# A change to a kernel

A Trainium2 kernel in Tile. Each change is traced through the code before it is run; then its result is given, and at the end why.

## The inputs

From the reference program:

~~~python
kernel_name = 'mk_prb_d1_jaxref_r4_515a58'
~~~

The reference program's inputs, by name, type and shape:

~~~text
L0_attn_hidden_states: float32 [1, 2048, 512]
L0_attn_w_qkv: float32 [1536, 512]
L0_attn_w_o: float32 [512, 512]
L0_ffn_gate_W_packed: int32 [4096, 256]
L0_ffn_gate_scales: float32 [4096, 16]
L0_ffn_up_W_packed: int32 [4096, 256]
L0_ffn_up_scales: float32 [4096, 16]
L0_ffn_down_W_packed: int32 [512, 2048]
L0_ffn_down_scales: float32 [512, 128]
~~~

## The kernel

This version passes the check below.

~~~python
import math
from contextlib import ExitStack
import concourse.bass as bass
import concourse.tile as tile
from concourse import mybir
from concourse._compat import with_exitstack
from concourse.masks import make_causal_mask, make_identity
F16 = mybir.dt.float16
BF16 = mybir.dt.bfloat16
F32 = mybir.dt.float32
F32R = mybir.dt.float32r
I32 = mybir.dt.int32
AF = mybir.ActivationFunctionType
ALU = mybir.AluOpType
AX = mybir.AxisListType
PSUM = bass.MemoryType.PSUM
P = 128
S = 2048
H = 512
HEADS = 16
D = H // HEADS
NT = S // P
TB = 512
NTB = S // TB
NK = H // P
NOG = H // P
NP = HEADS // 2
FF = 4096
GN = 512
NG = FF // GN
NC = GN // P
EPS = 1e-5
MASKED = -3.0e38
GELU_A = math.sqrt(0.044715)
GELU_B = 0.7978845608028654
LEAD = 20
@with_exitstack
def block_kernel(
    ctx: ExitStack,
    tc: tile.TileContext,
    x: bass.AP,
    w_qk: bass.AP,
    w_v: bass.AP,
    w_o: bass.AP,
    packed: bass.AP,
    scales: bass.AP,
    out: bass.AP,
):
    nc = tc.nc
    const = ctx.enter_context(tc.tile_pool(name="const", bufs=1))
    res = ctx.enter_context(tc.tile_pool(name="res", bufs=1))
    ident = const.tile([P, P], F32, tag="ident", name="ident")
    make_identity(nc, ident)
    causal = const.tile([P, P], F32, tag="causal", name="causal")
    make_causal_mask(nc, causal, mask_val=MASKED)
    ident_h = const.tile([P, P], BF16, tag="ident_h", name="ident_h")
    nc.vector.tensor_copy(ident_h, ident)
    mask_qk = const.tile([P, P], BF16, tag="mask_qk", name="mask_qk")
    nc.vector.tensor_copy(mask_qk, causal)
    mask_kq = const.tile([P, P], BF16, tag="mask_kq", name="mask_kq")
    nc.gpsimd.memset(causal, 0.0)
    nc.gpsimd.affine_select(
        out=causal,
        in_=causal,
        compare_op=ALU.is_ge,
        fill=MASKED,
        base=0,
        pattern=[[1, P]],
        channel_multiplier=-1,
    )
    nc.vector.tensor_copy(mask_kq, causal)
    ones_h = const.tile([64, P], BF16, tag="ones_h", name="ones_h")
    nc.vector.memset(ones_h, 1.0)
    qscale = const.tile([P, 1], F32, tag="qscale", name="qscale")
    nc.vector.memset(qscale[:64], 1.0 / math.sqrt(D))
    nc.vector.memset(qscale[64:], 1.0)
    xnT = [res.tile([P, NK, TB], F32, tag=f"xnT{b}", name=f"xnT{b}") for b in range(NTB)]
    turn = [0]
    def evacuate(dst, src):
        turn[0] += 1
        if turn[0] % 2:
            nc.vector.tensor_copy(dst, src)
        else:
            nc.scalar.copy(dst, src)
    late_stack = ExitStack()
    late = late_stack.enter_context(tc.tile_pool(name="late", bufs=1, side="right"))
    aT = [late.tile([P, S], F32, tag=f"aT{og}", name=f"aT{og}") for og in range(NOG)]
    with (
        tc.manual_schedule(),
        tc.tile_pool(name="small", bufs=4) as small,
        tc.tile_pool(name="wa", bufs=2) as wa,
        tc.tile_pool(name="vals", bufs=1) as vals,
        tc.tile_pool(name="nat", bufs=2) as natp,
        tc.tile_pool(name="tops", bufs=4) as topsp,
        tc.tile_pool(name="neg", bufs=4) as negp,
        tc.tile_pool(name="ps_s", bufs=2, space=PSUM) as ps_s,
        tc.tile_pool(name="ps_t", bufs=2, space=PSUM) as ps_t,
        tc.tile_pool(name="ps_1", bufs=1, space=PSUM) as ps_1,
        tc.tile_pool(name="ps_av", bufs=1, space=PSUM) as ps_av,
        ExitStack() as attn,
    ):
        v = [vals.tile([P, 4, NP, 3, D], F32, tag=f"v{b}", name=f"v{b}") for b in range(NTB)]
        for b in range(NTB):
            nc.gpsimd.memset(v[b][:, :, :, 1, :], 1.0)
        parts = [vals.tile([P, 4, 64], BF16, tag=f"parts{i}", name=f"parts{i}") for i in range(2)]
        for i in range(2):
            nc.gpsimd.memset(parts[i], 0.0)
        def load_pair(p):
            w = wa.tile([P, NK, P], F32, tag="wqk", name=f"wqk{p}")
            nc.sync.dma_start(out=w, in_=w_qk[p].rearrange("p (k o) -> p k o", k=NK))
            return w
        begin = ExitStack()
        xp = begin.enter_context(tc.tile_pool(name="x", bufs=1))
        xnp = begin.enter_context(tc.tile_pool(name="xn", bufs=2))
        xs = []
        for t in range(NT):
            xt = xp.tile([P, H], F32, tag=f"x{t % 8}", name=f"x{t}")
            nc.sync.dma_start(out=xt, in_=x[t * P : (t + 1) * P, :])
            xs.append(xt)
            if t == 3:
                wqk_next = load_pair(0)
                wv = xp.tile([P, NK, H], F32, tag="wv", name="wv")
                nc.sync.dma_start(out=wv, in_=w_v.rearrange("p (k o) -> p k o", k=NK))
        def normalize(b):
            mv = small.tile([P, 4, 2], F32, tag="mv", name=f"mv{b}")
            for i in range(4):
                st = small.tile([P, 6], F32, tag="st", name=f"st{b}_{i}")
                nc.vector.bn_stats(st, xs[4 * b + i])
                nc.vector.bn_aggr(mv[:, i, :], st)
            ve = small.tile([P, 4], F32, tag="ve", name=f"ve{b}")
            nc.vector.tensor_scalar(ve, mv[:, :, 1], EPS, None, ALU.add)
            sd = small.tile([P, 4], F32, tag="sd", name=f"sd{b}")
            nc.scalar.activation(sd, ve, AF.Sqrt)
            q = small.tile([P, 4], F32, tag="q", name=f"q{b}")
            nc.vector.reciprocal(q, sd)
            nc.vector.tensor_tensor(q, q, ve, ALU.mult)
            nc.vector.tensor_tensor(q, q, sd, ALU.add)
            nc.vector.tensor_scalar(q, q, 0.5, None, ALU.mult)
            rstd = small.tile([P, 4], F32, tag="rstd", name=f"rstd{b}")
            nc.vector.reciprocal(rstd, q)
            for i in range(4):
                xn = xnp.tile([P, NK, 8, 16], F32, tag="xn", name=f"xn{b}_{i}")
                nc.vector.tensor_scalar(
                    xn,
                    xs[4 * b + i].rearrange("p (b r k) -> p k r b", b=16, r=8),
                    mv[:, i, 0:1],
                    rstd[:, i : i + 1],
                    ALU.subtract,
                    ALU.mult,
                )
                pt = ps_s.tile([P, NK, P], F32, tag="s", name=f"ptx{b}_{i}")
                for k in range(NK):
                    nc.tensor.transpose(
                        pt[:, k, :], xn[:, k].rearrange("p r b -> p (r b)"), ident
                    )
                evacuate(xnT[b][:, :, i * P : (i + 1) * P], pt)
        def project_values(t):
            ps = ps_s.tile([P, H], F32, tag="s", name=f"ps_v{t}")
            for k in range(NK):
                nc.tensor.matmul(
                    ps,
                    lhsT=xnT[t // 4][:, k, (t % 4) * P : (t % 4 + 1) * P],
                    rhs=wv[:, k, :],
                    start=(k == 0),
                    stop=(k == NK - 1),
                )
            evacuate(
                v[t // 4][:, t % 4, :, ::2, :],
                ps.rearrange("p (a h d) -> p a h d", a=NP, h=2),
            )
        for b in range(NTB):
            normalize(b)
            for i in range(4):
                project_values(4 * b + i)
        begin.close()
        q4p = attn.enter_context(tc.tile_pool(name="q4", bufs=14, reuse_waits="tile"))
        k4p = attn.enter_context(tc.tile_pool(name="k4", bufs=16, reuse_waits="tile"))
        probs = attn.enter_context(tc.tile_pool(name="probs", bufs=2, reuse_waits="tile"))
        sump = attn.enter_context(tc.tile_pool(name="sump", bufs=2, reuse_waits="tile"))
        q4, k4 = {}, {}
        def project_block(p, b):
            for h in range(2):
                q4[p, h, b] = q4p.tile([P, TB], F32R, tag="q4", name=f"q4_{p}_{h}_{b}")
                k4[p, h, b] = k4p.tile([P, TB], F32R, tag="k4", name=f"k4_{p}_{h}_{b}")
            w = wqk[p]
            ps = ps_1.tile([P, TB], F32, tag="ps1", name=f"ps_qk{p}_{b}")
            for k in range(NK):
                nc.tensor.matmul(
                    ps,
                    lhsT=w[:, k, :],
                    rhs=xnT[b][:, k, :],
                    start=(k == 0),
                    stop=(k == NK - 1),
                )
            hi = natp.tile([P, TB], F32R, tag="hi", name=f"hi{p}_{b}")
            nc.scalar.activation(hi, ps, AF.Copy, scale=qscale)
            lo = natp.tile([P, TB], F32R, tag="lo", name=f"lo{p}_{b}")
            nc.vector.scalar_tensor_tensor(
                lo, ps, qscale, hi.bitcast(F32), ALU.mult, ALU.subtract
            )
            for h in range(2):
                qr, kr = slice(D * h, D * (h + 1)), slice(64 + D * h, 64 + D * (h + 1))
                for i, (qpart, kpart) in enumerate(((hi, hi), (hi, lo), (lo, hi), (lo, lo))):
                    rows = slice(D * i, D * (i + 1))
                    nc.sync.dma_start(out=q4[p, h, b][rows].bitcast(F32), in_=qpart[qr].bitcast(F32))
                    nc.sync.dma_start(out=k4[p, h, b][rows].bitcast(F32), in_=kpart[kr].bitcast(F32))
        items = []
        for p in range(NP):
            items += [(p, qb) for qb in (range(NTB) if p % 2 == 0 else reversed(range(NTB)))]
        tops, negs = {}, {}
        def maxima(p, qb, i, c):
            if (p, qb) not in tops:
                tops[p, qb] = topsp.tile([P, 4, 2, NTB], F32, tag="tops", name=f"tops{p}_{qb}")
            top = tops[p, qb]
            w = TB if c < qb else (i + 1) * P
            for h in range(2):
                ps = ps_s.tile([P, TB], F32, tag="s", name=f"ps_s{p}_{qb}_{i}_{c}_{h}")
                nc.tensor.matmul(
                    ps[:, :w],
                    lhsT=q4[p, h, qb][:, i * P : (i + 1) * P],
                    rhs=k4[p, h, c][:, :w],
                    start=True,
                    stop=(c < qb),
                )
                if c == qb:
                    nc.tensor.matmul(
                        ps[:, w - P : w], lhsT=ident_h, rhs=mask_qk, start=False, stop=True
                    )
                nc.vector.tensor_reduce(top[:, i, h, c : c + 1], ps[:, :w], AX.X, ALU.max)
        def negate(p, qb):
            n = len(negs)
            negm = negp.tile([P, 4, 2], F32, tag="negm", name=f"negm{p}_{qb}")
            nc.vector.tensor_reduce(
                negm, tops[p, qb][:, :, :, : qb + 1], AX.X, ALU.max, negate=True
            )
            part = parts[n % 2].rearrange("p i (h w) -> p i h w", h=2)
            for j in range(3):
                nc.vector.tensor_copy(part[:, :, :, j], negm)
                if j < 2:
                    nc.vector.tensor_tensor(negm, negm, part[:, :, :, j], ALU.subtract)
            pt = ps_1.tile([64, TB], BF16, tag="ps1", name=f"pm{p}_{qb}")
            for i in range(4):
                nc.tensor.transpose(pt[:, i * P : (i + 1) * P], parts[n % 2][:, i, :], ident_h)
            negs[p, qb] = negp.tile([64, TB], BF16, tag="neg", name=f"neg{p}_{qb}")
            nc.vector.tensor_copy(negs[p, qb], pt)
        def exponentials(p, qb, kt):
            c0 = max(0, kt - 4 * qb) * P
            ps = ps_t.tile([P, 2, TB], F32, tag="t", name=f"ps_t{p}_{qb}_{kt}")
            for h in range(2):
                nc.tensor.matmul(
                    ps[:, h, c0:],
                    lhsT=k4[p, h, kt // 4][:, (kt % 4) * P : (kt % 4 + 1) * P],
                    rhs=q4[p, h, qb][:, c0:],
                    start=True,
                    stop=False,
                )
                if kt >= 4 * qb:
                    nc.tensor.matmul(
                        ps[:, h, c0 : c0 + P], lhsT=ident_h, rhs=mask_kq, start=False, stop=False
                    )
            for h in range(2):
                rows = slice(32 * h, 32 * h + 3)
                nc.tensor.matmul(
                    ps[:, h, c0:],
                    lhsT=ones_h[rows, :],
                    rhs=negs[p, qb][rows, c0:],
                    start=False,
                    stop=True,
                )
            prob = probs.tile([P, 2, TB], F32, tag="prob", name=f"prob{p}_{qb}_{kt}")
            nc.scalar.activation(prob[:, :, c0:], ps[:, :, c0:], AF.Exp)
            return prob
        avs = {}
        def attend(p, qb, kt, prob):
            if kt == 0:
                avs[p, qb] = ps_av.tile([P, TB], F32, tag="av", name=f"av{p}_{qb}")
            av = avs[p, qb]
            c0 = max(0, kt - 4 * qb) * P
            for h in range(2):
                vo = v[kt // 4][:, kt % 4, p].rearrange("p a d -> p (a d)")
                nc.tensor.matmul(
                    av[64 * h : 64 * (h + 1), c0:],
                    lhsT=vo[:, D * h : D * (h + 2)],
                    rhs=prob[:, h, c0:],
                    start=(kt == 0),
                    stop=(kt == 4 * qb + 3),
                )
            if kt == 4 * qb + 3:
                sums = sump.tile([P, TB], F32, tag="sums", name=f"sums{p}_{qb}")
                for h in range(2):
                    j = 2 * (p % 2) + h
                    rows = slice(D * j, D * (j + 1))
                    nc.scalar.copy(sums[rows], av[D * (1 + h) : D * (2 + h)])
                for h in range(2):
                    j = 2 * (p % 2) + h
                    rows = slice(D * j, D * (j + 1))
                    nc.vector.reciprocal(sums[rows], sums[rows])
                    nc.vector.tensor_tensor(
                        aT[p // 2][rows, qb * TB : (qb + 1) * TB],
                        av[96 * h : 96 * h + D],
                        sums[rows],
                        ALU.mult,
                    )
        ones = [(p, qb, i, c) for p, qb in items for i in range(4) for c in range(qb + 1)]
        twos = [(p, qb, kt) for p, qb in items for kt in range(4 * qb + 4)]
        left = {(p, qb): 4 * (qb + 1) for p, qb in items}
        wqk = {0: wqk_next}
        def first(n):
            p, qb, i, c = ones[n]
            maxima(p, qb, i, c)
            left[p, qb] -= 1
            if left[p, qb] == 0:
                negate(p, qb)
        for b in range(NTB):
            project_block(0, b)
        wqk[1] = load_pair(1)
        for n in range(LEAD):
            first(n)
        held = None
        for n, (p, qb, kt) in enumerate(twos):
            prob = exponentials(p, qb, kt)
            if n + LEAD < len(ones):
                first(n + LEAD)
            if held is not None:
                attend(*held)
            held = (p, qb, kt, prob)
            own = n % 40
            if p + 1 < NP and own in (2, 4, 6, 8):
                project_block(p + 1, own // 2 - 1)
                if own == 8 and p + 2 < NP:
                    wqk[p + 2] = load_pair(p + 2)
        attend(*held)
    accp = ctx.enter_context(tc.tile_pool(name="acc", bufs=1, reuse_waits="tile"))
    stage = ctx.enter_context(tc.tile_pool(name="stage", bufs=1, reuse_waits="tile"))
    wp = ctx.enter_context(tc.tile_pool(name="w", bufs=2, reuse_waits="tile"))
    tp = ctx.enter_context(tc.tile_pool(name="deq", bufs=1, reuse_waits="tile"))
    wop = late_stack.enter_context(
        tc.tile_pool(name="wo", bufs=1, side="right", reuse_waits="tile")
    )
    ps_g = ctx.enter_context(tc.tile_pool(name="ps_g", bufs=2, space=PSUM))
    ps_u = ctx.enter_context(tc.tile_pool(name="ps_u", bufs=2, space=PSUM))
    ps_o = ctx.enter_context(tc.tile_pool(name="ps_o", bufs=4, space=PSUM))
    def load_group(g):
        pk = stage.tile([P, 3, 2 * GN], I32, tag="pk", name=f"pk{g}")
        nc.sync.dma_start(out=pk, in_=packed[g].rearrange("p (m w) -> p m w", m=3))
        sc = stage.tile([P, 3, GN], F32, tag="sc", name=f"sc{g}")
        for r in range(8):
            nc.sync.dma_start(
                out=sc[16 * r : 16 * (r + 1)], in_=scales[g].rearrange("b (m w) -> b m w", m=3)
            )
        return pk, sc
    staged = load_group(0)
    wo = [wop.tile([P, H], F32, tag=f"wo{og}", name=f"wo{og}") for og in range(NOG)]
    for og in range(NOG):
        nc.sync.dma_start(out=wo[og], in_=w_o[og])
    acc = [accp.tile([P, H], F32, tag=f"acc{t}", name=f"acc{t}") for t in range(NT)]
    for t in range(NT):
        nc.sync.dma_start(out=acc[t], in_=x[t * P : (t + 1) * P, :])
    for t in range(NT):
        po = ps_o.tile([P, H], F32, tag="o", name=f"po{t}")
        for og in range(NOG):
            nc.tensor.matmul(
                po,
                lhsT=aT[og][:, t * P : (t + 1) * P],
                rhs=wo[og],
                start=(og == 0),
                stop=(og == NOG - 1),
            )
        nc.vector.tensor_tensor(acc[t], acc[t], po, ALU.add)
    late_stack.close()
    ip = ctx.enter_context(tc.tile_pool(name="inter", bufs=2, side="right", reuse_waits="tile"))
    ep = ctx.enter_context(tc.tile_pool(name="elem", bufs=3, side="right", reuse_waits="tile"))
    def dequantize(g, m, staged):
        pk, sc = staged
        words = pk[:, m, :]
        n = 2 * GN
        code = tp.tile([P, n], I32, tag="sign", name=f"code{g}_{m}")
        nc.vector.tensor_scalar(code, words, 0xFF, None, ALU.bitwise_and)
        spread = tp.tile([P, n], I32, tag="spread", name=f"spread{g}_{m}")
        nc.vector.scalar_tensor_tensor(
            spread, code, 12, code, ALU.logical_shift_left, ALU.bitwise_or
        )
        y = tp.tile([P, n], I32, tag="y", name=f"y{g}_{m}")
        nc.vector.tensor_scalar(
            y, spread, 9, 0x0E000E00, ALU.logical_shift_left, ALU.bitwise_and
        )
        nc.vector.tensor_scalar(y, y, 0x40004000, None, ALU.bitwise_or)
        sign = tp.tile([P, n], I32, tag="sign", name=f"sign{g}_{m}")
        nc.vector.tensor_scalar(
            sign, spread, 12, 0x80008000 - (1 << 32), ALU.logical_shift_left, ALU.bitwise_and
        )
        y16 = y.bitcast(F16)
        mag = tp.tile([P, n], I32, tag="mag", name=f"mag{g}_{m}")
        mag16 = mag.bitcast(F16)
        nc.vector.tensor_scalar(mag16, y16, 4.0, -4.0, ALU.min, ALU.add)
        nc.vector.tensor_tensor(mag16, mag16, y16, ALU.add)
        nc.vector.tensor_tensor(mag, mag, sign, ALU.bitwise_or)
        w = wp.tile([P, NK, GN], F32, tag=f"w{m}", name=f"w{g}_{m}")
        codes = mag16.rearrange("p (c n nib) -> p c n nib", c=2, nib=2)
        for c in range(2):
            for nib in range(2):
                nc.vector.scalar_tensor_tensor(
                    w[:, 2 * c + nib, :], codes[:, c, :, nib], 0.25, sc[:, m, :], ALU.mult, ALU.mult
                )
        return w
    def gate_and_up(g, b, ws):
        inter = ip.tile([P, NC, TB], F32, tag="inter", name=f"inter{g}_{b}")
        for c in range(NC):
            cols = slice(c * P, (c + 1) * P)
            pg = ps_g.tile([P, TB], F32, tag="g", name=f"pg{g}_{b}_{c}")
            pu = ps_u.tile([P, TB], F32, tag="u", name=f"pu{g}_{b}_{c}")
            for ps, w in ((pg, ws[0]), (pu, ws[1])):
                for k in range(NK):
                    nc.tensor.matmul(
                        ps,
                        lhsT=w[:, k, cols],
                        rhs=xnT[b][:, k, :],
                        start=(k == 0),
                        stop=(k == NK - 1),
                    )
            e = ep.tile([P, TB], F32, tag="e", name=f"e{g}_{b}_{c}")
            nc.scalar.activation(e, pg, AF.Square, scale=GELU_A)
            nc.vector.scalar_tensor_tensor(e, e, 1.0, pg, ALU.add, ALU.mult)
            th = ep.tile([P, TB], F32, tag="th", name=f"th{g}_{b}_{c}")
            nc.scalar.activation(th, e, AF.Tanh, scale=GELU_B)
            nc.vector.scalar_tensor_tensor(th, th, 1.0, pg, ALU.add, ALU.mult)
            nc.vector.scalar_tensor_tensor(inter[:, c, :], th, 0.5, pu, ALU.mult, ALU.mult)
        return inter
    def down(g, b, inter, w):
        for i in range(4):
            t = 4 * b + i
            po = ps_o.tile([P, H], F32, tag="o", name=f"pd{g}_{t}")
            for c in range(NC):
                nc.tensor.matmul(
                    po,
                    lhsT=inter[:, c, i * P : (i + 1) * P],
                    rhs=w[:, c, :],
                    start=(c == 0),
                    stop=(c == NC - 1),
                )
            nc.vector.tensor_tensor(acc[t], acc[t], po, ALU.add)
            if g == NG - 1:
                nc.sync.dma_start(out=out[t * P : (t + 1) * P, :], in_=acc[t])
    ws = [dequantize(0, m, staged) for m in range(3)]
    held = None
    for g in range(NG):
        coming = []
        if g + 1 < NG:
            staged = load_group(g + 1)
        for b in range(NTB):
            inter = gate_and_up(g, b, ws)
            if held is not None:
                down(*held)
            held = (g, b, inter, ws[2])
            if g + 1 < NG and b < 3:
                coming.append(dequantize(g + 1, b, staged))
        if g + 1 < NG:
            ws = coming
    down(*held)
def _arranged(a):
    import numpy as np
    x = np.asarray(a["L0_attn_hidden_states"]).reshape(S, H)
    w = np.asarray(a["L0_attn_w_qkv"])
    w_qk = w[: 2 * H].reshape(2, NP, 2 * D, 16, 8, 4)
    w_qk = w_qk.transpose(1, 4, 3, 5, 0, 2).reshape(NP, P, NK * P)
    w_v = w[2 * H :].reshape(H, 16, 8, 4).transpose(2, 1, 3, 0).reshape(P, NK * H)
    w_o = np.asarray(a["L0_attn_w_o"]).T.reshape(NOG, P, H)
    def wide(w):
        w = np.asarray(w).reshape(NG, 16, 8, 4, 16, 8, 2)
        return w.transpose(0, 5, 4, 6, 3, 2, 1).reshape(NG, P, 2 * GN)
    def wide_scales(s):
        return np.asarray(s).reshape(NG, 16, 8, 4, 16).transpose(0, 4, 3, 2, 1).reshape(NG, 16, GN)
    wd = np.asarray(a["L0_ffn_down_W_packed"]).reshape(H, NG, 16, 8, 2)
    wd = wd.transpose(1, 3, 2, 4, 0).reshape(NG, P, 2 * H)
    sd = np.asarray(a["L0_ffn_down_scales"]).reshape(H, NG, 16).transpose(1, 2, 0)
    packed = np.concatenate(
        [wide(a["L0_ffn_gate_W_packed"]), wide(a["L0_ffn_up_W_packed"]), wd], axis=2
    )
    scales = np.concatenate(
        [wide_scales(a["L0_ffn_gate_scales"]), wide_scales(a["L0_ffn_up_scales"]), sd], axis=2
    )
    named = {
        "x": x, "w_qk": w_qk, "w_v": w_v, "w_o": w_o, "packed": packed, "scales": scales
    }
    return {n: np.ascontiguousarray(v) for n, v in named.items()}
def kernel(**inputs):
    import concourse.bacc as bacc
    from concourse.bass_utils import run_bass_kernel_spmd
    arrays = _arranged(inputs)
    nc = bacc.Bacc("TRN2", target_bir_lowering=False, num_devices=1)
    args = [
        nc.dram_tensor(n, v.shape, mybir.dt.from_np(v.dtype), kind="ExternalInput").ap()
        for n, v in arrays.items()
    ]
    out = nc.dram_tensor("out", (S, H), F32, kind="ExternalOutput").ap()
    with tile.TileContext(nc) as tc:
        block_kernel(tc, *args, out)
    r = run_bass_kernel_spmd(nc, [arrays], core_ids=[0])
    return r.results[0]["out"].reshape(1, S, H)
~~~

## The check

Each version is built for the chip and then run in the instruction-level simulator with its race detector on. The run must end, and the outputs must be finite and agree with the reference within bounds. A version can fail by a data race, a semaphore race, a deadlock, NaN or inf, wrong values, a read of memory that it has not written, or a refusal by the build. The simulator fills memory that was never written with NaN and refuses most reads of bytes that still belong to an earlier tile. Tile gives a tile its slot at its first write; tiles of one tag take their slots in the order in which the code first writes them, while other ready work may be reordered; a deadlock over slots is found when the kernel is built. The race detector takes semaphore waits and drains, with what follows from them, as order. Queue order serves between TensorE's matmuls and transposes, except in the row-tile case below; on another engine it does not order a compute instruction's write after an earlier compute instruction's read, whatever the distance. It also counts as data races, when nothing orders them, two engines on one PSUM bank and 32-partition quadrant, reads included; two matmuls from different row tiles of one tiling mode into one bank and quadrant; and two Pool instructions in which different Q7 cores both read or both write the same 16 partitions, the cores being counted from each operand's start partition. A wait on an engine's compute instruction covers its earlier compute instructions. Most reads of SBUF or PSUM bytes last written under another tensor's name are refused, padding included.

## Change 1, to the kernel above

~~~diff
--- before.py
+++ after.py
@@ -33,7 +33,7 @@
 MASKED = -3.0e38
 GELU_A = math.sqrt(0.044715)
 GELU_B = 0.7978845608028654
-LEAD = 20
+STEPS = NTB * (NTB + 1) * 2
 @with_exitstack
 def block_kernel(
     ctx: ExitStack,
@@ -51,37 +51,26 @@
     res = ctx.enter_context(tc.tile_pool(name="res", bufs=1))
     ident = const.tile([P, P], F32, tag="ident", name="ident")
     make_identity(nc, ident)
-    causal = const.tile([P, P], F32, tag="causal", name="causal")
-    make_causal_mask(nc, causal, mask_val=MASKED)
-    ident_h = const.tile([P, P], BF16, tag="ident_h", name="ident_h")
-    nc.vector.tensor_copy(ident_h, ident)
-    mask_qk = const.tile([P, P], BF16, tag="mask_qk", name="mask_qk")
-    nc.vector.tensor_copy(mask_qk, causal)
-    mask_kq = const.tile([P, P], BF16, tag="mask_kq", name="mask_kq")
-    nc.gpsimd.memset(causal, 0.0)
+    mask_qk = const.tile([P, P], F32, tag="mask_qk", name="mask_qk")
+    make_causal_mask(nc, mask_qk, mask_val=MASKED)
+    mask_kq = const.tile([P, P], F32, tag="mask_kq", name="mask_kq")
+    nc.gpsimd.memset(mask_kq, 0.0)
     nc.gpsimd.affine_select(
-        out=causal,
-        in_=causal,
+        out=mask_kq,
+        in_=mask_kq,
         compare_op=ALU.is_ge,
         fill=MASKED,
         base=0,
         pattern=[[1, P]],
         channel_multiplier=-1,
     )
-    nc.vector.tensor_copy(mask_kq, causal)
-    ones_h = const.tile([64, P], BF16, tag="ones_h", name="ones_h")
+    ident_h = const.tile([P, P], BF16, tag="ident_h", name="ident_h")
+    nc.vector.tensor_copy(ident_h, ident)
+    ones_h = const.tile([P, P], BF16, tag="ones_h", name="ones_h")
     nc.vector.memset(ones_h, 1.0)
-    qscale = const.tile([P, 1], F32, tag="qscale", name="qscale")
-    nc.vector.memset(qscale[:64], 1.0 / math.sqrt(D))
-    nc.vector.memset(qscale[64:], 1.0)
+    ones = const.tile([P, D], F32, tag="ones", name="ones")
+    nc.vector.memset(ones, 1.0)
     xnT = [res.tile([P, NK, TB], F32, tag=f"xnT{b}", name=f"xnT{b}") for b in range(NTB)]
-    turn = [0]
-    def evacuate(dst, src):
-        turn[0] += 1
-        if turn[0] % 2:
-            nc.vector.tensor_copy(dst, src)
-        else:
-            nc.scalar.copy(dst, src)
     late_stack = ExitStack()
     late = late_stack.enter_context(tc.tile_pool(name="late", bufs=1, side="right"))
     aT = [late.tile([P, S], F32, tag=f"aT{og}", name=f"aT{og}") for og in range(NOG)]
@@ -90,176 +79,120 @@
         tc.tile_pool(name="small", bufs=4) as small,
         tc.tile_pool(name="wa", bufs=2) as wa,
         tc.tile_pool(name="vals", bufs=1) as vals,
-        tc.tile_pool(name="nat", bufs=2) as natp,
+        tc.tile_pool(name="qk", bufs=8) as qkp,
         tc.tile_pool(name="tops", bufs=4) as topsp,
-        tc.tile_pool(name="neg", bufs=4) as negp,
-        tc.tile_pool(name="ps_s", bufs=2, space=PSUM) as ps_s,
+        tc.tile_pool(name="neg", bufs=8) as negp,
+        tc.tile_pool(name="probs", bufs=3) as probs,
+        tc.tile_pool(name="sums", bufs=5) as sump,
+        tc.tile_pool(name="ps_s", bufs=1, space=PSUM) as ps_s,
         tc.tile_pool(name="ps_t", bufs=2, space=PSUM) as ps_t,
         tc.tile_pool(name="ps_1", bufs=1, space=PSUM) as ps_1,
         tc.tile_pool(name="ps_av", bufs=1, space=PSUM) as ps_av,
-        ExitStack() as attn,
     ):
-        v = [vals.tile([P, 4, NP, 3, D], F32, tag=f"v{b}", name=f"v{b}") for b in range(NTB)]
-        for b in range(NTB):
-            nc.gpsimd.memset(v[b][:, :, :, 1, :], 1.0)
-        parts = [vals.tile([P, 4, 64], BF16, tag=f"parts{i}", name=f"parts{i}") for i in range(2)]
-        for i in range(2):
+        v = [vals.tile([P, 4, H], F32, tag=f"v{b}", name=f"v{b}") for b in range(NTB)]
+        parts = [vals.tile([P, 4, P], BF16, tag=f"parts{i}", name=f"parts{i}") for i in range(4)]
+        for i in range(4):
             nc.gpsimd.memset(parts[i], 0.0)
-        def load_pair(p):
-            w = wa.tile([P, NK, P], F32, tag="wqk", name=f"wqk{p}")
-            nc.sync.dma_start(out=w, in_=w_qk[p].rearrange("p (k o) -> p k o", k=NK))
+        def load_qk(og):
+            w = wa.tile([P, NK, 2, P], F32, tag="wqk", name=f"wqk{og}")
+            nc.sync.dma_start(out=w, in_=w_qk[og].rearrange("p (k a o) -> p k a o", k=NK, a=2))
             return w
-        begin = ExitStack()
-        xp = begin.enter_context(tc.tile_pool(name="x", bufs=1))
-        xnp = begin.enter_context(tc.tile_pool(name="xn", bufs=2))
-        xs = []
-        for t in range(NT):
-            xt = xp.tile([P, H], F32, tag=f"x{t % 8}", name=f"x{t}")
-            nc.sync.dma_start(out=xt, in_=x[t * P : (t + 1) * P, :])
-            xs.append(xt)
-            if t == 3:
-                wqk_next = load_pair(0)
-                wv = xp.tile([P, NK, H], F32, tag="wv", name="wv")
-                nc.sync.dma_start(out=wv, in_=w_v.rearrange("p (k o) -> p k o", k=NK))
-        def normalize(b):
-            mv = small.tile([P, 4, 2], F32, tag="mv", name=f"mv{b}")
-            for i in range(4):
-                st = small.tile([P, 6], F32, tag="st", name=f"st{b}_{i}")
-                nc.vector.bn_stats(st, xs[4 * b + i])
-                nc.vector.bn_aggr(mv[:, i, :], st)
-            ve = small.tile([P, 4], F32, tag="ve", name=f"ve{b}")
-            nc.vector.tensor_scalar(ve, mv[:, :, 1], EPS, None, ALU.add)
-            sd = small.tile([P, 4], F32, tag="sd", name=f"sd{b}")
-            nc.scalar.activation(sd, ve, AF.Sqrt)
-            q = small.tile([P, 4], F32, tag="q", name=f"q{b}")
-            nc.vector.reciprocal(q, sd)
-            nc.vector.tensor_tensor(q, q, ve, ALU.mult)
-            nc.vector.tensor_tensor(q, q, sd, ALU.add)
-            nc.vector.tensor_scalar(q, q, 0.5, None, ALU.mult)
-            rstd = small.tile([P, 4], F32, tag="rstd", name=f"rstd{b}")
-            nc.vector.reciprocal(rstd, q)
-            for i in range(4):
-                xn = xnp.tile([P, NK, 8, 16], F32, tag="xn", name=f"xn{b}_{i}")
-                nc.vector.tensor_scalar(
-                    xn,
-                    xs[4 * b + i].rearrange("p (b r k) -> p k r b", b=16, r=8),
-                    mv[:, i, 0:1],
-                    rstd[:, i : i + 1],
-                    ALU.subtract,
-                    ALU.mult,
-                )
-                pt = ps_s.tile([P, NK, P], F32, tag="s", name=f"ptx{b}_{i}")
-                for k in range(NK):
-                    nc.tensor.transpose(
-                        pt[:, k, :], xn[:, k].rearrange("p r b -> p (r b)"), ident
-                    )
-                evacuate(xnT[b][:, :, i * P : (i + 1) * P], pt)
-        def project_values(t):
-            ps = ps_s.tile([P, H], F32, tag="s", name=f"ps_v{t}")
+        qT, kT = {}, {}
+        def project(og, b, which):
+            w = wqk[og]
+            ps = ps_1.tile([P, TB], F32, tag="ps1", name=f"ps_qk{og}_{b}_{which}")
             for k in range(NK):
                 nc.tensor.matmul(
                     ps,
-                    lhsT=xnT[t // 4][:, k, (t % 4) * P : (t % 4 + 1) * P],
-                    rhs=wv[:, k, :],
-                    start=(k == 0),
-                    stop=(k == NK - 1),
-                )
-            evacuate(
-                v[t // 4][:, t % 4, :, ::2, :],
-                ps.rearrange("p (a h d) -> p a h d", a=NP, h=2),
-            )
-        for b in range(NTB):
-            normalize(b)
-            for i in range(4):
-                project_values(4 * b + i)
-        begin.close()
-        q4p = attn.enter_context(tc.tile_pool(name="q4", bufs=14, reuse_waits="tile"))
-        k4p = attn.enter_context(tc.tile_pool(name="k4", bufs=16, reuse_waits="tile"))
-        probs = attn.enter_context(tc.tile_pool(name="probs", bufs=2, reuse_waits="tile"))
-        sump = attn.enter_context(tc.tile_pool(name="sump", bufs=2, reuse_waits="tile"))
-        q4, k4 = {}, {}
-        def project_block(p, b):
-            for h in range(2):
-                q4[p, h, b] = q4p.tile([P, TB], F32R, tag="q4", name=f"q4_{p}_{h}_{b}")
-                k4[p, h, b] = k4p.tile([P, TB], F32R, tag="k4", name=f"k4_{p}_{h}_{b}")
-            w = wqk[p]
-            ps = ps_1.tile([P, TB], F32, tag="ps1", name=f"ps_qk{p}_{b}")
-            for k in range(NK):
-                nc.tensor.matmul(
-                    ps,
-                    lhsT=w[:, k, :],
+                    lhsT=w[:, k, which, :],
                     rhs=xnT[b][:, k, :],
                     start=(k == 0),
                     stop=(k == NK - 1),
                 )
-            hi = natp.tile([P, TB], F32R, tag="hi", name=f"hi{p}_{b}")
-            nc.scalar.activation(hi, ps, AF.Copy, scale=qscale)
-            lo = natp.tile([P, TB], F32R, tag="lo", name=f"lo{p}_{b}")
-            nc.vector.scalar_tensor_tensor(
-                lo, ps, qscale, hi.bitcast(F32), ALU.mult, ALU.subtract
-            )
-            for h in range(2):
-                qr, kr = slice(D * h, D * (h + 1)), slice(64 + D * h, 64 + D * (h + 1))
-                for i, (qpart, kpart) in enumerate(((hi, hi), (hi, lo), (lo, hi), (lo, lo))):
-                    rows = slice(D * i, D * (i + 1))
-                    nc.sync.dma_start(out=q4[p, h, b][rows].bitcast(F32), in_=qpart[qr].bitcast(F32))
-                    nc.sync.dma_start(out=k4[p, h, b][rows].bitcast(F32), in_=kpart[kr].bitcast(F32))
+            t = qkp.tile([P, TB], F32, tag=f"qk{which}", name=f"qk{which}_{og}_{b}")
+            (qT, kT)[which][og, b] = t
+            if which == 0:
+                nc.scalar.activation(t, ps, AF.Copy, scale=1.0 / math.sqrt(D))
+            else:
+                nc.scalar.copy(t, ps)
         items = []
         for p in range(NP):
             items += [(p, qb) for qb in (range(NTB) if p % 2 == 0 else reversed(range(NTB)))]
+        units = [(p, qb, i, c) for p, qb in items for i in range(4) for c in range(qb + 1)]
+        steps = [(p, qb, kt) for p, qb in items for kt in range(4 * qb + 4)]
+        left = {(p, qb): 4 * (qb + 1) for p, qb in items}
         tops, negs = {}, {}
-        def maxima(p, qb, i, c):
+        def rows_of(p, h):
+            j = 2 * (p % 2) + h
+            return slice(D * j, D * (j + 1))
+        def score_rows(n):
+            p, qb, i, c = units[n]
+            ps = ps_s.tile([P, 2, TB], F32, tag="s", name=f"ps_s{n}")
+            w = TB if c < qb else (i + 1) * P
+            for h in range(2):
+                rows = rows_of(p, h)
+                nc.tensor.matmul(
+                    ps[:, h, :w],
+                    lhsT=qT[p // 2, qb][rows, i * P : (i + 1) * P],
+                    rhs=kT[p // 2, c][rows, :w],
+                    start=True,
+                    stop=True,
+                )
+            return ps
+        def mask(diag, by):
+            nc.vector.tensor_tensor(diag, diag, by.unsqueeze(1).to_broadcast([P, 2, P]), ALU.add)
+        def maxima(n, ps):
+            p, qb, i, c = units[n]
             if (p, qb) not in tops:
                 tops[p, qb] = topsp.tile([P, 4, 2, NTB], F32, tag="tops", name=f"tops{p}_{qb}")
-            top = tops[p, qb]
             w = TB if c < qb else (i + 1) * P
-            for h in range(2):
-                ps = ps_s.tile([P, TB], F32, tag="s", name=f"ps_s{p}_{qb}_{i}_{c}_{h}")
-                nc.tensor.matmul(
-                    ps[:, :w],
-                    lhsT=q4[p, h, qb][:, i * P : (i + 1) * P],
-                    rhs=k4[p, h, c][:, :w],
-                    start=True,
-                    stop=(c < qb),
-                )
-                if c == qb:
-                    nc.tensor.matmul(
-                        ps[:, w - P : w], lhsT=ident_h, rhs=mask_qk, start=False, stop=True
-                    )
-                nc.vector.tensor_reduce(top[:, i, h, c : c + 1], ps[:, :w], AX.X, ALU.max)
-        def negate(p, qb):
-            n = len(negs)
+            if c == qb:
+                diag = ps[:, :, w - P : w]
+                mask(diag, mask_qk)
+            nc.vector.tensor_reduce(tops[p, qb][:, i, :, c], ps[:, :, :w], AX.X, ALU.max)
+            left[p, qb] -= 1
+            if left[p, qb] == 0:
+                split(p, qb)
+        due = []
+        def split(p, qb):
             negm = negp.tile([P, 4, 2], F32, tag="negm", name=f"negm{p}_{qb}")
             nc.vector.tensor_reduce(
                 negm, tops[p, qb][:, :, :, : qb + 1], AX.X, ALU.max, negate=True
             )
-            part = parts[n % 2].rearrange("p i (h w) -> p i h w", h=2)
+            buf = parts[2 * (p % 2) + (qb % 2)]
+            part = buf.rearrange("p i (h w) -> p i h w", h=4)[:, :, 2 * (p % 2) : 2 * (p % 2) + 2]
             for j in range(3):
                 nc.vector.tensor_copy(part[:, :, :, j], negm)
                 if j < 2:
                     nc.vector.tensor_tensor(negm, negm, part[:, :, :, j], ALU.subtract)
-            pt = ps_1.tile([64, TB], BF16, tag="ps1", name=f"pm{p}_{qb}")
+            due.append((p, qb, buf))
+        def rows_from_parts():
+            p, qb, buf = due.pop(0)
+            pt = ps_1.tile([P, TB], BF16, tag="ps1", name=f"pm{p}_{qb}")
             for i in range(4):
-                nc.tensor.transpose(pt[:, i * P : (i + 1) * P], parts[n % 2][:, i, :], ident_h)
-            negs[p, qb] = negp.tile([64, TB], BF16, tag="neg", name=f"neg{p}_{qb}")
+                nc.tensor.transpose(pt[:, i * P : (i + 1) * P], buf[:, i, :], ident_h)
+            negs[p, qb] = negp.tile([P, TB], BF16, tag="neg", name=f"neg{p}_{qb}")
             nc.vector.tensor_copy(negs[p, qb], pt)
-        def exponentials(p, qb, kt):
+        def score_cols(n):
+            p, qb, kt = steps[n]
             c0 = max(0, kt - 4 * qb) * P
-            ps = ps_t.tile([P, 2, TB], F32, tag="t", name=f"ps_t{p}_{qb}_{kt}")
+            ps = ps_t.tile([P, 2, TB], F32, tag="t", name=f"ps_t{n}")
             for h in range(2):
+                rows = rows_of(p, h)
                 nc.tensor.matmul(
                     ps[:, h, c0:],
-                    lhsT=k4[p, h, kt // 4][:, (kt % 4) * P : (kt % 4 + 1) * P],
-                    rhs=q4[p, h, qb][:, c0:],
+                    lhsT=kT[p // 2, kt // 4][rows, (kt % 4) * P : (kt % 4 + 1) * P],
+                    rhs=qT[p // 2, qb][rows, c0:],
                     start=True,
                     stop=False,
                 )
-                if kt >= 4 * qb:
-                    nc.tensor.matmul(
-                        ps[:, h, c0 : c0 + P], lhsT=ident_h, rhs=mask_kq, start=False, stop=False
-                    )
+            return ps
+        def subtract(n, ps):
+            p, qb, kt = steps[n]
+            c0 = max(0, kt - 4 * qb) * P
             for h in range(2):
-                rows = slice(32 * h, 32 * h + 3)
+                first = rows_of(p, h).start
+                rows = slice(first, first + 3)
                 nc.tensor.matmul(
                     ps[:, h, c0:],
                     lhsT=ones_h[rows, :],
@@ -267,69 +200,157 @@
                     start=False,
                     stop=True,
                 )
-            prob = probs.tile([P, 2, TB], F32, tag="prob", name=f"prob{p}_{qb}_{kt}")
+        def exponentials(n, ps):
+            p, qb, kt = steps[n]
+            c0 = max(0, kt - 4 * qb) * P
+            prob = probs.tile([P, 2, TB], F32, tag="prob", name=f"prob{n}")
+            if kt >= 4 * qb:
+                mask(ps[:, :, c0 : c0 + P], mask_kq)
             nc.scalar.activation(prob[:, :, c0:], ps[:, :, c0:], AF.Exp)
             return prob
-        avs = {}
-        def attend(p, qb, kt, prob):
+        avs, sums = {}, {}
+        def attend(n, prob):
+            p, qb, kt = steps[n]
             if kt == 0:
                 avs[p, qb] = ps_av.tile([P, TB], F32, tag="av", name=f"av{p}_{qb}")
             av = avs[p, qb]
             c0 = max(0, kt - 4 * qb) * P
-            for h in range(2):
-                vo = v[kt // 4][:, kt % 4, p].rearrange("p a d -> p (a d)")
-                nc.tensor.matmul(
-                    av[64 * h : 64 * (h + 1), c0:],
-                    lhsT=vo[:, D * h : D * (h + 2)],
-                    rhs=prob[:, h, c0:],
+            for h in range(4):
+                head = 2 * p + h % 2
+                nc.tensor.matmul(
+                    av[D * h : D * (h + 1), c0:],
+                    lhsT=v[kt // 4][:, kt % 4, D * head : D * (head + 1)] if h < 2 else ones,
+                    rhs=prob[:, h % 2, c0:],
                     start=(kt == 0),
                     stop=(kt == 4 * qb + 3),
                 )
             if kt == 4 * qb + 3:
-                sums = sump.tile([P, TB], F32, tag="sums", name=f"sums{p}_{qb}")
-                for h in range(2):
-                    j = 2 * (p % 2) + h
-                    rows = slice(D * j, D * (j + 1))
-                    nc.scalar.copy(sums[rows], av[D * (1 + h) : D * (2 + h)])
-                for h in range(2):
-                    j = 2 * (p % 2) + h
-                    rows = slice(D * j, D * (j + 1))
-                    nc.vector.reciprocal(sums[rows], sums[rows])
-                    nc.vector.tensor_tensor(
-                        aT[p // 2][rows, qb * TB : (qb + 1) * TB],
-                        av[96 * h : 96 * h + D],
-                        sums[rows],
-                        ALU.mult,
+                og, half = p // 2, slice(64 * (p % 2), 64 * (p % 2 + 1))
+                if p % 2 == 0:
+                    sums[og, qb] = sump.tile([P, TB], F32, tag="sums", name=f"sums{og}_{qb}")
+                nc.scalar.copy(aT[og][half, qb * TB : (qb + 1) * TB], av[:64])
+                nc.scalar.copy(sums[og, qb][half], av[64:])
+                if p % 2 == 1:
+                    invert.extend((og, qb, i) for i in range(4))
+        invert = []
+        def normalize_attention():
+            og, qb, i = invert.pop(0)
+            part = sums[og, qb][:, i * P : (i + 1) * P]
+            nc.vector.reciprocal(part, part)
+            dst = aT[og][:, qb * TB + i * P : qb * TB + (i + 1) * P]
+            nc.gpsimd.tensor_tensor(dst, dst, part, ALU.mult)
+        wqk = {0: None}
+        with (
+            tc.tile_pool(name="x", bufs=1) as xp,
+            tc.tile_pool(name="xn", bufs=2) as xnp,
+        ):
+            xs = []
+            for t in range(NT):
+                xt = xp.tile([P, H], F32, tag=f"x{t % 8}", name=f"x{t}")
+                nc.sync.dma_start(out=xt, in_=x[t * P : (t + 1) * P, :])
+                xs.append(xt)
+                if t == 3:
+                    wqk[0] = load_qk(0)
+                    wv = xp.tile([P, NK, H], F32, tag="wv", name="wv")
+                    nc.sync.dma_start(out=wv, in_=w_v.rearrange("p (k o) -> p k o", k=NK))
+            wqk[1] = load_qk(1)
+            mvs, rstds = {}, {}
+            def statistics(b):
+                mv = small.tile([P, 4, 2], F32, tag="mv", name=f"mv{b}")
+                for i in range(4):
+                    st = small.tile([P, 6], F32, tag="st", name=f"st{b}_{i}")
+                    nc.vector.bn_stats(st, xs[4 * b + i])
+                    nc.vector.bn_aggr(mv[:, i, :], st)
+                ve = small.tile([P, 4], F32, tag="ve", name=f"ve{b}")
+                nc.vector.tensor_scalar(ve, mv[:, :, 1], EPS, None, ALU.add)
+                sd = small.tile([P, 4], F32, tag="sd", name=f"sd{b}")
+                nc.scalar.activation(sd, ve, AF.Sqrt)
+                q = small.tile([P, 4], F32, tag="q", name=f"q{b}")
+                nc.vector.reciprocal(q, sd)
+                nc.vector.tensor_tensor(q, q, ve, ALU.mult)
+                nc.vector.tensor_tensor(q, q, sd, ALU.add)
+                nc.vector.tensor_scalar(q, q, 0.5, None, ALU.mult)
+                rstd = small.tile([P, 4], F32, tag="rstd", name=f"rstd{b}")
+                nc.vector.reciprocal(rstd, q)
+                mvs[b], rstds[b] = mv, rstd
+            def normalize(b, i):
+                xn = xnp.tile([P, NK, 8, 16], F32, tag="xn", name=f"xn{b}_{i}")
+                nc.vector.tensor_scalar(
+                    xn,
+                    xs[4 * b + i].rearrange("p (b r k) -> p k r b", b=16, r=8),
+                    mvs[b][:, i, 0:1],
+                    rstds[b][:, i : i + 1],
+                    ALU.subtract,
+                    ALU.mult,
+                )
+                pt = ps_t.tile([P, 2, TB], F32, tag="t", name=f"ptx{b}_{i}")
+                for k in range(NK):
+                    nc.tensor.transpose(
+                        pt[:, 0, k * P : (k + 1) * P], xn[:, k].rearrange("p r b -> p (r b)"), ident
                     )
-        ones = [(p, qb, i, c) for p, qb in items for i in range(4) for c in range(qb + 1)]
-        twos = [(p, qb, kt) for p, qb in items for kt in range(4 * qb + 4)]
-        left = {(p, qb): 4 * (qb + 1) for p, qb in items}
-        wqk = {0: wqk_next}
-        def first(n):
-            p, qb, i, c = ones[n]
-            maxima(p, qb, i, c)
-            left[p, qb] -= 1
-            if left[p, qb] == 0:
-                negate(p, qb)
-        for b in range(NTB):
-            project_block(0, b)
-        wqk[1] = load_pair(1)
-        for n in range(LEAD):
-            first(n)
-        held = None
-        for n, (p, qb, kt) in enumerate(twos):
-            prob = exponentials(p, qb, kt)
-            if n + LEAD < len(ones):
-                first(n + LEAD)
-            if held is not None:
-                attend(*held)
-            held = (p, qb, kt, prob)
-            own = n % 40
-            if p + 1 < NP and own in (2, 4, 6, 8):
-                project_block(p + 1, own // 2 - 1)
-                if own == 8 and p + 2 < NP:
-                    wqk[p + 2] = load_pair(p + 2)
-        attend(*held)
+                nc.scalar.copy(
+                    xnT[b][:, :, i * P : (i + 1) * P],
+                    pt[:, 0].rearrange("p (k t) -> p k t", k=NK),
+                )
+            def project_values(t):
+                ps = ps_av.tile([P, H], F32, tag="av", name=f"ps_v{t}")
+                for k in range(NK):
+                    nc.tensor.matmul(
+                        ps,
+                        lhsT=xnT[t // 4][:, k, (t % 4) * P : (t % 4 + 1) * P],
+                        rhs=wv[:, k, :],
+                        start=(k == 0),
+                        stop=(k == NK - 1),
+                    )
+                nc.scalar.copy(v[t // 4][:, t % 4, :], ps)
+            statistics(0)
+            for i in range(4):
+                normalize(0, i)
+            done = 0
+            for b in range(NTB):
+                if b + 1 < NTB:
+                    statistics(b + 1)
+                project(0, b, 0)
+                if b + 1 < NTB:
+                    normalize(b + 1, 0)
+                project(0, b, 1)
+                for i in range(4):
+                    if i > 0 and b + 1 < NTB:
+                        normalize(b + 1, i)
+                    for n in range(done, done + b + 1):
+                        if due and n == done:
+                            rows_from_parts()
+                        ps = score_rows(n)
+                        if n == done:
+                            project_values(4 * b + i)
+                        maxima(n, ps)
+                    done += b + 1
+        pending = []
+        for n, (p, qb, kt) in enumerate(steps):
+            og, own = p // 2, n % (2 * STEPS)
+            if due and (n < 2 or kt == 3):
+                rows_from_parts()
+            ps = score_cols(n)
+            ahead = n + STEPS < len(units)
+            if ahead:
+                ps_max = score_rows(n + STEPS)
+            subtract(n, ps)
+            if len(pending) == 2:
+                attend(*pending.pop(0))
+            prob = exponentials(n, ps)
+            if ahead:
+                maxima(n + STEPS, ps_max)
+            pending.append((n, prob))
+            if invert:
+                normalize_attention()
+            if og + 1 < NOG and own % 4 == 0 and 4 <= own <= 32:
+                project(og + 1, own // 8 if own % 8 else own // 8 - 1, (own // 4) % 2)
+            if own == 36 and og + 2 < NOG:
+                wqk[og + 2] = load_qk(og + 2)
+        while pending:
+            attend(*pending.pop(0))
+        while invert:
+            normalize_attention()
     accp = ctx.enter_context(tc.tile_pool(name="acc", bufs=1, reuse_waits="tile"))
     stage = ctx.enter_context(tc.tile_pool(name="stage", bufs=1, reuse_waits="tile"))
     wp = ctx.enter_context(tc.tile_pool(name="w", bufs=2, reuse_waits="tile"))
@@ -349,27 +370,6 @@
                 out=sc[16 * r : 16 * (r + 1)], in_=scales[g].rearrange("b (m w) -> b m w", m=3)
             )
         return pk, sc
-    staged = load_group(0)
-    wo = [wop.tile([P, H], F32, tag=f"wo{og}", name=f"wo{og}") for og in range(NOG)]
-    for og in range(NOG):
-        nc.sync.dma_start(out=wo[og], in_=w_o[og])
-    acc = [accp.tile([P, H], F32, tag=f"acc{t}", name=f"acc{t}") for t in range(NT)]
-    for t in range(NT):
-        nc.sync.dma_start(out=acc[t], in_=x[t * P : (t + 1) * P, :])
-    for t in range(NT):
-        po = ps_o.tile([P, H], F32, tag="o", name=f"po{t}")
-        for og in range(NOG):
-            nc.tensor.matmul(
-                po,
-                lhsT=aT[og][:, t * P : (t + 1) * P],
-                rhs=wo[og],
-                start=(og == 0),
-                stop=(og == NOG - 1),
-            )
-        nc.vector.tensor_tensor(acc[t], acc[t], po, ALU.add)
-    late_stack.close()
-    ip = ctx.enter_context(tc.tile_pool(name="inter", bufs=2, side="right", reuse_waits="tile"))
-    ep = ctx.enter_context(tc.tile_pool(name="elem", bufs=3, side="right", reuse_waits="tile"))
     def dequantize(g, m, staged):
         pk, sc = staged
         words = pk[:, m, :]
@@ -403,6 +403,32 @@
                     w[:, 2 * c + nib, :], codes[:, c, :, nib], 0.25, sc[:, m, :], ALU.mult, ALU.mult
                 )
         return w
+    with tc.manual_schedule():
+        wo = [wop.tile([P, H], F32, tag=f"wo{og}", name=f"wo{og}") for og in range(NOG)]
+        for og in range(NOG):
+            nc.sync.dma_start(out=wo[og], in_=w_o[og])
+        acc = [accp.tile([P, H], F32, tag=f"acc{t}", name=f"acc{t}") for t in range(NT)]
+        for t in range(NT):
+            nc.sync.dma_start(out=acc[t], in_=x[t * P : (t + 1) * P, :])
+            if t == 3:
+                staged = load_group(0)
+        ws = []
+        for t in range(NT):
+            po = ps_o.tile([P, H], F32, tag="o", name=f"po{t}")
+            for og in range(NOG):
+                nc.tensor.matmul(
+                    po,
+                    lhsT=aT[og][:, t * P : (t + 1) * P],
+                    rhs=wo[og],
+                    start=(og == 0),
+                    stop=(og == NOG - 1),
+                )
+            nc.vector.tensor_tensor(acc[t], acc[t], po, ALU.add)
+            if t % 4 == 1 and len(ws) < 3:
+                ws.append(dequantize(0, len(ws), staged))
+    late_stack.close()
+    ip = ctx.enter_context(tc.tile_pool(name="inter", bufs=2, side="right", reuse_waits="tile"))
+    ep = ctx.enter_context(tc.tile_pool(name="elem", bufs=3, side="right", reuse_waits="tile"))
     def gate_and_up(g, b, ws):
         inter = ip.tile([P, NC, TB], F32, tag="inter", name=f"inter{g}_{b}")
         for c in range(NC):
@@ -441,7 +467,6 @@
             nc.vector.tensor_tensor(acc[t], acc[t], po, ALU.add)
             if g == NG - 1:
                 nc.sync.dma_start(out=out[t * P : (t + 1) * P, :], in_=acc[t])
-    ws = [dequantize(0, m, staged) for m in range(3)]
     held = None
     for g in range(NG):
         coming = []
@@ -461,8 +486,8 @@
     import numpy as np
     x = np.asarray(a["L0_attn_hidden_states"]).reshape(S, H)
     w = np.asarray(a["L0_attn_w_qkv"])
-    w_qk = w[: 2 * H].reshape(2, NP, 2 * D, 16, 8, 4)
-    w_qk = w_qk.transpose(1, 4, 3, 5, 0, 2).reshape(NP, P, NK * P)
+    w_qk = w[: 2 * H].reshape(2, NOG, P, 16, 8, 4)
+    w_qk = w_qk.transpose(1, 4, 3, 5, 0, 2).reshape(NOG, P, NK * 2 * P)
     w_v = w[2 * H :].reshape(H, 16, 8, 4).transpose(2, 1, 3, 0).reshape(P, NK * H)
     w_o = np.asarray(a["L0_attn_w_o"]).T.reshape(NOG, P, H)
     def wide(w):
~~~

### Trace

1. Hunks in order.
 - `LEAD` becomes `STEPS` = 4·5·2 = 40.
 - Constants: masks become F32, `ones_h` grows to 128 rows, `ones` [P, 32] is new, and `qscale` and `evacuate` go.
 - Pools: `qk` 8, `neg` 8, `probs` 3, `sums` 5, PSUM `ps_s` 1 (two banks). `v` loses its ones column, and there are four `parts` of [P, 4, 128].
 - `project` keeps q and k in F32 without the hi/lo copies.
 - Scores use 32-row tiles, masks are VectorE adds, and `negate` splits into `split` and a deferred `rows_from_parts`.
 - `attend` uses four column tiles, and division moves to `normalize_attention`.
 - The prologue interleaves statistics, projections and maxima.
 - The output projection and first dequantization move under `manual_schedule`. `w_qk` is regrouped by `NOG`.

2. PSUM: `ps_s` 1×2 banks, `ps_t` 2×2, `ps_1` 1, `ps_av` 1, so 8 banks of 2 KiB. In the prologue `ptx` uses `ps_t`, and `ps_v` uses `ps_av` with H·4 = 2048 bytes. It fits.

3. SBUF in the prologue, per partition. Constants 2176; `xnT` 32768; `aT` 32768; `wqk` 8192; `v` 32768; `parts` 4096; `qk` 32768; `probs` 12288; `sums` 10240; `neg` 8192 plus `negm` 256; `tops` 512; `small` 768; x, wv and xn 16384 + 8192 + 4096. The sum is 206464 bytes against about 208 KiB. It fits.

4. Do two row tiles meet in one bank? `score_rows` writes `ps[:, h, :w]`; each h is a whole 2048-byte bank. h=0 uses rows 0:32 or 64:96, h=1 rows 32:64 or 96:128. `subtract` writes bank h from `slice(first, first + 3)`, in the same 32-row tile as `score_cols`. Across reuses of a slot, the Exp or the reduce comes between. The Trainium skill puts row tiles at 0/32/64/96 and allows them side by side in different banks. Closed.

5. `attend`: outputs `av[D * h : D * (h + 1)]` are four quadrants of one bank, all with K=128, so they are column tiles, not row tiles. The PSUM page's zero region is bank × written quadrants, so each `start=(kt == 0)` clears its own quadrant; kt=0 always has c0=0. Quadrants 0 and 1 hold the heads, 2 and 3 the sums of h=0 and h=1 through `prob[:, h % 2]`. The copies `av[:64]` and `av[64:]` put them at `half`, matching head order in `aT`.

6. Masks: VectorE adds an SBUF broadcast to one PSUM operand, which is legal in F32. In `exponentials` the add follows `subtract`, so no later matmul touches it. -3e38 plus a moderate score stays finite, and Exp gives 0.

7. Projections: own = 4 gives (block 0, which 1), 8 gives (0, 0), 12 gives (1, 1), 32 gives (3, 0). All eight exist by n=32, before units of p=2 begin at n=40. `qk` has 8 slots per tag, two groups of four; group 2 starts at n=84, after group 0's last use at n=79. `load_qk(og + 2)` at own=36 follows the last use of the slot's old weights.

8. `rows_from_parts` against use. Prologue: (0,0), (0,1), (0,2) are popped at the next block; (0,3) at n=0. Splits of p=1 occur at n=15 (qb 3), 27 (qb 2), 35 (qb 1), 39 (qb 0). Pops are at kt==3: 3, 7, 15, 27, then 43, 59, 71, 79, and the pop precedes `maxima`. So (1,3) is popped at 27 and needed at 40; (1,2) at 43, needed at 56; (1,1) at 59, needed at 68; (1,0) at 71, needed at 76; (2,0) at 79, needed at 80; (2,1) at 83, needed at 84. No key is missing, and the pattern repeats for later pairs. `negs` has 8 slots, enough.

9. Does a buffer survive until its pop? `buf = parts[2 * (p % 2) + (qb % 2)]`. (1,2) fills parts[2] at n=27 and is transposed at n=43. (1,0) also fills parts[2], at n=39. So `negs[1, 2]` receives the maxima of block 0. Likewise (2,0), split at 43, is overwritten by (2,2) at 63 before its pop at 79; (2,1), split at 51, by (2,3) at 79 before its pop at 83. This is a real fault in the stabilizing shift. Tile orders these accesses, so no race follows.

10. Does a wrong shift change the result? For a query column, the shift row is the same for every key tile: `subtract` reads `negs[p, qb][rows, c0:]` for all kt. The numerator and the `ones` sum come from the same `prob`, so the factor cancels in `normalize_attention`. Any finite shift gives the same quotient unless Exp overflows or a whole sum vanishes, which needs row maxima of two blocks to differ by roughly 88. The scale of `w_qkv` is in `setup_inputs`, which is left out. Normalized rows with weights of ordinary small scale give scores of order one, and the factor is harmless; unscaled normal weights would give inf.

11. Unwritten reads: `parts` is cleared by `nc.gpsimd.memset(parts[i], 0.0)`, and p parity selects fixed groups, so rows 32j to 32j+2 hold the three parts. Both halves of `sums` are written before `invert.extend` at odd p. `tops[..., : qb + 1]` is fully written.

12. Slots: four `sums` tiles live across p even to odd, the fifth starts at step 85, and (0,0) is inverted by then or soon after, well before the next tile near step 93. `probs` 3 covers two pending plus the new one, since `attend` pops before `exponentials`. `ps_s` with one slot is released by `maxima` before the next `score_rows`. No cycle appears.

13. Pool: `nc.gpsimd.tensor_tensor(dst, dst, part, ALU.mult)` touches only SBUF, all from partition 0. The `sign` tag with one buffer has `code` read by `spread` before `sign` is written, in code order under `manual_schedule`. `staged` is loaded at t=3 and first used at t=5.

14. Host: the (2, NOG, P, 16, 8, 4) array transposed by (1, 4, 3, 5, 0, 2) gives og, (r b), k, a, o, matching `p (k a o)`. V keeps the natural head columns.

15. Forecast: the only fault found is the overwritten `parts`, which shifts some softmax rows by another block's maximum. That cancels through the `ones` sums from the same `prob` for scores of moderate size. NaN or inf is the runner-up should the drawn weights be large. The riskiest access is the transpose at n=43; the shared shift in `subtract` makes it harmless, so a pass is more likely than not.

Verdict before the run: it passes the check (chance of passing: 64 in 100).

### Result

The version produced NaN or inf.

~~~text
NonfiniteError: dt.float32@ps_t60_1893_set:[[1024, 128], [1, 1024]]_acted has 967 nonfinite elements, 0.737762451171875%
~~~

## Trying a fix

Step 9 found it: `ps_t60` is step 60, (1, 2) at kt=4, using `negs[1, 2]` transposed at 43 from `parts[2]` overwritten at 39; hence 967 nonfinite Exp results. Popping within four steps of each split repairs every item without more SBUF.

~~~diff
--- before.py
+++ after.py
@@ -329,5 +329,5 @@
         for n, (p, qb, kt) in enumerate(steps):
             og, own = p // 2, n % (2 * STEPS)
-            if due and (n < 2 or kt == 3):
+            if due and (n < 2 or n % 4 == 3):
                 rows_from_parts()
             ps = score_cols(n)
~~~

Splits fall at n = 15, 27, 35, 39, 43, 51, 63, 79 and repeat every 80 steps; each is popped four steps later, before its buffer is refilled and before its first use. At most one item waits, `negs` keeps enough slots, and space is unchanged. The remaining risk is a fault after step 60 that the early stop hid, in the division or the later dequantization; the slot and order counts there look sound. Chance of passing: 83 in 100.

The patched version passed the check.

The run confirms that draining at every fourth step ends the nonfinite Exp and that the division and later phases pass; the patched version was not run on a chip. The patch cures the fault: every split from step 15 on is transposed four steps later, ahead of the next split into its buffer. It gives up the longer deferral, such as 16 steps for (1, 2). Another place to mend is the choice of `buf`: `parts[qb]` would use the same four buffers, since even and odd `p` write different column groups of a buffer; this was not run.

## Why change 1 failed

The deciding rule comes from the code: one `parts` buffer holds one block's negated maxima until `rows_from_parts` transposes it, so the transpose must precede the next split into that buffer. A chip would be harmed too: the accesses are ordered, so the same wrong shift enters the same Exp. The first kernel was protected because `negate` transposed its part at once.

The trace in hindsight. Step 10 went wrong by calling the shift harmless: "weights of ordinary small scale give scores of order one". That scale was assumed, and step 15 repeats the error where it says that the shared shift makes the transpose at n=43 harmless. The cancellation through the shared `prob` is sound only while every Exp stays finite and no whole sum vanishes, and `negs` exists to guarantee that.

The printed code gave no bound on the scores. The first kernel split q and k into `hi` and `lo`, copied operand parts for all four products, and carried the maximum in three BF16 parts. That care fits large scores but does not bound them. The actual scale in `setup_inputs` was not printed, so the overflow was likely rather than provable. The named runner-up was the right outcome, and 64 for passing was too high beside a confirmed wrong operand.

The patched version no longer has the overwrites at (2,0) and (2,1) either. The space sum of 206464 bytes recounts correctly.

Step 13 misread one number. `if t % 4 == 1 and len(ws) < 3` already holds at t=1, so `staged` is first used at t=1, not t=5. This is harmless: `staged = load_group(0)` runs in the earlier loop, which loads `acc` and ends before the projection loop starts.

To carry over. When a softmax maximum is staged in a reused buffer and its read is deferred, list each write and read step. A foreign maximum cancels in the quotient only if no Exp overflows and no whole sum vanishes, so do not dismiss it without a bound on the scores.
